# A change to a kernel

A Trainium2 kernel in raw Bass. Each change is traced through the code before it is run; then its result is given, and at the end why.

## The inputs

From the reference program:

~~~python
kernel_name = 'mk_seq_postln_d1_jaxref_r4_c2d5fe'
~~~

The reference program's inputs, by name, type and shape:

~~~text
L0_attn_x: float32 [16, 512, 256]
L0_attn_Wq: float32 [256, 256]
L0_attn_Wk: float32 [256, 256]
L0_attn_Wv: float32 [256, 256]
L0_attn_Wo: float32 [256, 256]
L0_ffn_k0: bool [512, 1024]
L0_ffn_k1: bool [1024, 1024]
L0_ffn_k2: bool [1024, 256]
L0_ffn_s0: float32 []
L0_ffn_s1: float32 []
L0_ffn_s2: float32 []
~~~

## The kernel

This version passes the check below. Parts that the changes do not touch are left out, as marked.

~~~python
from contextlib import ExitStack
import numpy as np
import concourse.bass as bass
from concourse import mybir
from concourse.alu_op_type import AluOpType as ALU
# ... lines 6 to 11 stand in the diff
H = 16
DH = D // H
C = T // P
G = D // P
PAIRS = P // (2 * DH)
F = 1024
FT = F // P
PHI_EPS = 1e-6
LN_EPS = 1e-5
CLAMP = 18.0
X_SCALE = 2.0 ** 11
# ... lines 23 to 37 stand in the diff
    ctx = ExitStack()
    with ctx:
        def sb(name, shape, dt=F32):
            return ctx.enter_context(nc.sbuf_tensor(name, shape, dt))
        def sem(name):
            return ctx.enter_context(nc.semaphore(name))
        def tally(name, per):
            return Tally(sem(name), per)
# ... lines 46 to 57 stand in the diff
        s_raw = sb("s_raw", [P, 3])
        s_neg = sb("s_neg", [P, 3])
# ... lines 60 to 63 left out
        out_scale = sb("out_scale", [P, 2])
        phi_eps = sb("phi_eps", [P, 1])
        consts = sb("consts", [P, 2])
        xt_sb = sb("xt_sb", [P, G, T])
        x_sb = sb("x_sb", [P, C, D])
# ... lines 69 to 83 stand in the diff
        mv1 = sb("mv1", [P, C, 2])
        rs1 = sb("rs1", [P, C, 2])
        x1 = sb("x1", [P, C, D])
        x1h = sb("x1h", [P, C, D], F16)
        x1l = sb("x1l", [P, C, D], F16)
        x1_keep = sb("x1_keep", [P, C, D])
# ... lines 90 to 100 stand in the diff
        att_ps = [bank("att_ps0"), bank("att_ps1")]
        s_ps = [bank("s_ps0"), bank("s_ps1")]
        h1_ps = ffn_ps + s_ps
        num_ps = bank("num_ps")
        kv_ps = bank("kv_ps")
        num_v = num_ps[:, 0:G * P].rearrange("p (g t) -> p g t", g=G)
        kv_v = kv_ps[:, 0:G * P].rearrange("p (g t) -> p g t", g=G)
        wk_in, wq_in, wvo_in = sem("wk_in"), sem("wq_in"), sem("wvo_in")
        const_in, k0_in, k1_in, k2_in = sem("const_in"), sem("k0_in"), sem("k1_in"), sem("k2_in")
        scal = sem("scal")
        lnc_ready = sem("lnc_ready")
        zeroed = sem("zeroed")
        w0_ready, w12_ready = sem("w0_ready"), sem("w12_ready")
        xt_in = tally("xt_in", 16)
        x_in = [tally(f"x_in{c}", 16) for c in range(C)]
        y_out = [tally(f"y_out{c}", 16) for c in range(C)]
        att_full = tally("att_full", ATT_JOBS)
        clamped = tally("clamped", 4)
        exped = tally("exped", 4)
# ... lines 120 to 131 stand in the diff
        den_ready = tally("den_ready", G)
        rden_ready = tally("rden_ready", C)
        attn_ready = tally("attn_ready", C)
        ln1_sum = tally("ln1_sum", C)
        ln1_step = tally("ln1_step", 2 * C)
# ... lines 137 to 141 left out
        x1_kept = tally("x1_kept", 1)
        x1t_ready = [tally(f"x1t_ready{i}", 1) for i in range(2)]
        high_ready = tally("high_ready", 2 * FT)
        low_ready = tally("low_ready", 2 * FT)
        ln2_sum = tally("ln2_sum", C)
# ... lines 147 to 157 stand in the diff
                sp.wait_ge(att_full.sem, att_full.at(b - 1, 6))
                load_x(b)
                for c in range(C):
                    sp.wait_ge(ln1_sum.sem, ln1_sum.at(b - 1, c + 1))
                    load_rows(b, c)
            def store(f):
                for c in range(C):
                    sp.wait_ge(y_ready.sem, y_ready.at(f, c + 1))
                    sp.dma_start(out_rows[f, :, c, :], y[:, c, :]).then_inc(y_out[c].sem, 16)
            sp.dma_start(wk[:], wk_t.rearrange("(g p) n -> p g n", p=P)).then_inc(wk_in, 16)
            load_x(0)
            sp.dma_start(wq[:], wq_t.rearrange("(g p) n -> p g n", p=P)).then_inc(wq_in, 16)
            sp.dma_start(wv[:], wv_t.rearrange("(g p) n -> p g n", p=P)).then_inc(wvo_in, 16)
# ... lines 171 to 183 stand in the diff
                sp.wait_ge(y_out[c].sem, y_out[c].at(B, 16))
        @block.tensor
        def _(pe):
            def att_bank(b, n, first=False):
                if n >= 12:
                    pe.wait_ge(ln1_sum.sem, ln1_sum.at(b, n - 11))
                elif n >= 10:
# ... lines 191 to 200 stand in the diff
            def hidden1_bank(f, m):
# ... lines 202 to 208 stand in the diff
            def ffn_bank(f, n):
                if n >= 4 + 2 * FT:
                    pe.wait_ge(ln2_sum.sem, ln2_sum.at(f, C + n - 3 - 2 * FT))
                elif n >= 4 + FT:
                    pe.wait_ge(low_ready.sem, low_ready.at(f, n - 3))
                elif n >= 2 + FT:
                    pe.wait_ge(low_ready.sem, low_ready.at(f, n - 5))
# ... lines 216 to 229 stand in the diff
                        mm = pe.matmul(ps[:, i * D:(i + 1) * D], xt_sb[:, d, c * P:(c + 1) * P], wv[:, d, :],
                                       start=(d == 0), stop=(d == G - 1))
                mm.then_inc(att_full.sem, 1)
            def transpose_k(b, n, chunks):
                ps = att_bank(b, n)
                pe.wait_ge(feat.sem, feat.at(b, 2))
                for i, c in enumerate(chunks):
                    for g in range(G):
# ... lines 238 to 260 stand in the diff
                    for g in range(G):
# ... lines 262 to 275 stand in the diff
                if c < C - 1:
                    pe.wait_ge(kt_ready.sem, kt_ready.at(b, c + 1))
                    for g in range(G):
                        v = vpad[:, c, g * PAIRS:(g + 1) * PAIRS, :].rearrange(
                            "p a (q e) -> p a q e", e=DH)[:, :, 0:4:3, :]
                        mm = pe.matmul(kv_v[:, g, :], k_tok[:, c, g * P:(g + 1) * P], v,
                                       start=(c == 0 and g == 0), stop=True, skip_group_check=True)
                    mm.then_inc(kv_full.sem, 1)
            def project_out(b, c):
                ps = att_bank(b, 10 + c)
                pe.wait_ge(attn_ready.sem, attn_ready.at(b, c + 1))
                for g in range(G):
                    mm = pe.matmul(ps[:, 0:D], attn[:, g, :], wo[:, g, :],
                                   start=(g == 0), stop=(g == G - 1))
                mm.then_inc(att_full.sem, 1)
            def transpose_x1(f, half):
                ps = ffn_bank(f, half)[:].bitcast(F16).rearrange("p (c h g t) -> p c h g t", c=2, h=2, g=G)
                pe.wait_ge(x1l_ready.sem, x1l_ready.at(f, 2 * half + 2))
                for i in range(2):
                    for h, part in enumerate((x1h, x1l)):
                        for g in range(G):
                            mm = pe.transpose(ps[:, i, h, g, :],
                                              part[:, 2 * half + i, g * P:(g + 1) * P], ident16[:])
                mm.then_inc(ffn_full.sem, 1)
            def hidden1(f, m):
                ps = hidden1_bank(f, m)
# ... lines 302 to 304 left out
                for d in range(G):
                    for h in range(2):
# ... lines 307 to 323 stand in the diff
                for d in range(FT):
                    if c == 0:
                        pe.wait_ge(low_ready.sem, low_ready.at(f, FT + d + 1))
                    for h in range(2):
                        mm = pe.matmul(ps[:, 0:D], h2[:, h, d, c * P:(c + 1) * P], w2[:, d, :],
                                       start=(d == 0 and h == 0), stop=(d == FT - 1 and h == 1))
                mm.then_inc(ffn_full.sem, 1)
            def step(b, f):
# ... lines 332 to 398 stand in the diff
            pe.wait_ge(w12_ready, 2 * FT)
            with pe.Fori(0, B - 1) as f:
                step(f + 1, f)
            step(None, B - 1)
        @block.scalar
        def _(act):
            def exp_log(b, n):
                s = soft[:, n % 2, :]
                act.wait_ge(clamped.sem, clamped.at(b, n + 1))
# ... lines 408 to 415 stand in the diff
                    of = att_ps[half][:, i * D:(i + 1) * D].rearrange("p (a q e) -> p a q e", q=2, e=DH)
                    act.activation(to, of, ACT.Copy).then_inc(v_ready.sem, 1)
            def keep_k(b, n, chunks):
                act.wait_ge(att_full.sem, att_full.at(b, n + 1))
                for i, c in enumerate(chunks):
                    act.activation(k_tok[:, c, :], att_ps[n % 2][:, i * D:(i + 1) * D],
                                   ACT.Copy).then_inc(kt_ready.sem, 1)
            def denominator(b, g):
                act.wait_ge(att_full.sem, att_full.at(b, 9 + g))
                act.activation(den[:, g, :], att_ps[g][:], ACT.Identity, bias=phi_eps[:]).then_inc(den_ready.sem, 1)
            def high_x1(b, c):
                act.wait_ge(x1_ready.sem, x1_ready.at(b, c + 1))
                act.activation(x1h[:, c, :], x1[:, c, :], ACT.Copy, scale=X_SCALE).then_inc(x1h_ready.sem, 1)
            def keep_x1(f):
                act.wait_ge(x1_ready.sem, x1_ready.at(f, C))
                act.wait_ge(ln2_sum.sem, ln2_sum.at(f, C))
                act.activation(x1_keep[:], x1[:], ACT.Copy).then_inc(x1_kept.sem, 1)
            def keep_x1t(f):
                act.wait_ge(ffn_full.sem, ffn_full.at(f, 1))
                act.activation(x1t[:, :, :, 0:2 * P].rearrange("p h g (c t) -> p c (h g) t", c=2),
                               ffn_ps[0][:].bitcast(F16).rearrange("p (c h t) -> p c h t", c=2, h=2 * G),
                               ACT.Copy).then_inc(x1t_ready[0].sem, 1)
            def high(f, layer, m):
                n = layer * FT + m
                act.wait_ge(ffn_full.sem, ffn_full.at(f, 2 + n + 1))
                to, of = ((h1, h1_ps[m % 4]), (h2, ffn_ps[m % 2]))[layer]
                act.activation(to[:, 0, m, :], of[:], ACT.Relu).then_inc(high_ready.sem, 1)
# ... lines 443 to 492 stand in the diff
                act.wait_ge(k2_in, 16)
                for d in range(FT):
                    act.activation(w1[:, d, :], k1_raw[:, d, :], ACT.Identity, bias=c1[:, 1:2],
                                   scale=c1[:, 0:1]).then_inc(w12_ready, 1)
# ... lines 497 to 503 stand in the diff
            act.dma_start(s_raw[:], s_in).then_inc(const_in, 16)
            act.sem_inc(x1_kept.sem, 1)
            act.sem_inc(ln2_sum.sem, C)
            for c in range(C):
                act.sem_inc(y_out[c].sem, 16)
# ... lines 509 to 511 left out
            with act.Fori(0, B - 1) as f:
                step(f + 1, f)
            step(None, B - 1)
# ... lines 515 to 521 stand in the diff
                dve.wait_ge(logged.sem, logged.at(b, n + 1))
                to = (kf, qf)[n // 2][:, n % 2, :]
# ... lines 524 to 545 stand in the diff
                                  ALU.mult).then_inc(kv_ready.sem, 1)
            def statistics(b, c, r, st, mv, step_):
                dve.bn_stats(st[:, 0:6], r[:, c, :]).then_inc(step_.sem, 1)
                dve.wait_ge(step_.sem, step_.at(b, 2 * c + 1))
                dve.tensor_copy(st[:, 6:7], st[:, 0:1])
                dve.bn_aggr(mv[:, c, :], st[:, 0:6]).then_inc(step_.sem, 1)
            def norm1(b, c):
                n = 10 + c
                dve.wait_ge(att_full.sem, att_full.at(b, n + 1))
# ... lines 555 to 559 left out
            def normalise1(b, c):
                dve.wait_ge(ln1_stat.sem, ln1_stat.at(b, 2 * c + 2))
                dve.wait_ge(x1_kept.sem, x1_kept.at(b, 1))
                dve.tensor_scalar(x1[:, c, :], r1[:, c, :], mv1[:, c, 0:1], rs1[:, c, 1:2], ALU.subtract,
# ... lines 564 to 571 stand in the diff
                dve.scalar_tensor_tensor(out=x1l[:, c, :], in0=x1[:, c, :], scalar=X_SCALE,
                                         in1=x1h[:, c, :], op0=ALU.mult,
                                         op1=ALU.subtract).then_inc(x1l_ready.sem, 1)
# ... lines 575 to 579 left out
            def low(f, layer, m):
                n = layer * FT + m
                to, of = ((h1, h1_ps[m % 4]), (h2, ffn_ps[m % 2]))[layer]
                dve.wait_ge(high_ready.sem, high_ready.at(f, n + 1))
                dve.scalar_tensor_tensor(out=to[:, 1, m, :], in0=of[:], scalar=0.0,
                                         in1=to[:, 0, m, :], op0=ALU.max,
                                         op1=ALU.subtract).then_inc(low_ready.sem, 1)
            def norm2(f, c):
# ... lines 588 to 675 stand in the diff
                for g in range(G):
                    dve.tensor_tensor(w0[:, g, :], k0_raw[:, g, :], k0_raw[:, G + g, :],
                                      ALU.subtract).then_inc(scal, 1)
                dve.wait_ge(scal, 10)
                for g in range(G):
                    dve.tensor_scalar(w0[:, g, :], w0[:, g, :], c0[:], None, ALU.mult).then_inc(w0_ready, 1)
            dve.sem_inc(s_done.sem, 2)
            dve.memset(phi_eps[:], PHI_EPS).then_inc(scal, 1)
            dve.memset(vpad[:], 0.0).then_inc(zeroed, 1)
            dve.wait_ge(const_in, CONST_IN)
            dve.tensor_scalar(s_neg[:], s_raw[:], 0.0, None, ALU.is_lt).then_inc(scal, 1)
            dve.wait_ge(scal, 2)
            dve.scalar_tensor_tensor(out=s_sign[:], in0=s_raw[:], scalar=0.0, in1=s_neg[:], op0=ALU.is_gt,
                                     op1=ALU.subtract).then_inc(scal, 1)
            dve.wait_ge(scal, 3)
            dve.tensor_tensor(s_abs[:], s_raw[:], s_sign[:], ALU.mult).then_inc(scal, 1)
            dve.tensor_scalar(c1[:, 0:1], s_sign[:, 1:2], 2 * H2_SCALE / H1_SCALE, None,
                              ALU.mult).then_inc(scal, 1)
            dve.tensor_scalar(c1[:, 1:2], s_sign[:, 1:2], -H2_SCALE / H1_SCALE, None,
                              ALU.mult).then_inc(scal, 1)
            dve.tensor_scalar(c0[:], s_sign[:, 0:1], 2 * H1_SCALE / X_SCALE, None, ALU.mult).then_inc(scal, 1)
            dve.tensor_copy(ident16[:], ident[:]).then_inc(scal, 1)
            dve.wait_ge(scal, 4)
            dve.tensor_scalar(out_scale[:, 0:1], s_abs[:, 0:1], s_abs[:, 1:2], 4.0 / H2_SCALE, ALU.mult,
                              ALU.mult).then_inc(w0_ready, 1)
            dve.wait_ge(w0_ready, 1)
            dve.tensor_scalar(out_scale[:, 1:2], out_scale[:, 0:1], s_raw[:, 2:3], None,
                              ALU.mult).then_inc(w0_ready, 1)
            step(0, None, first_weights)
            with dve.Fori(0, B - 1) as f:
                step(f + 1, f)
# ... lines 707 to 721 stand in the diff
                pool.wait_ge(stat.sem, stat.at(b, 2 * c + 1))
                pool.tensor_tensor(rs[:, c, 1:2], rs[:, c, 0:1], consts[:, 1:2], ALU.pow).then_inc(stat.sem, 1)
# ... lines 724 to 743 stand in the diff
            pool.wait_ge(const_in, CONST_IN)
            step(0, None)
            with pool.Fori(0, B - 1) as f:
                step(f + 1, f)
            step(None, B - 1)
def kernel(L0_attn_x, L0_attn_Wq, L0_attn_Wk, L0_attn_Wv, L0_attn_Wo, L0_ffn_k0, L0_ffn_k1, L0_ffn_k2,
# ... lines 750 to 754 left out
    arrays = {
# ... lines 756 to 761 left out
        "k0": np.ascontiguousarray(L0_ffn_k0),
        "k1": np.ascontiguousarray(L0_ffn_k1),
        "k2": np.ascontiguousarray(L0_ffn_k2),
        "s": np.ascontiguousarray(np.broadcast_to(
# ... lines 766 to 772 stand in the diff
    ins = [nc.dram_tensor(f"{n}_dram", a.shape, mybir.dt.from_np(a.dtype), kind="ExternalInput").ap()
           for n, a in arrays.items()]
    out = nc.dram_tensor("out_dram", (B, T, D), F32, kind="ExternalOutput").ap()
    layer_kernel(nc, *ins, out)
    r = run_bass_kernel_spmd(nc, [{f"{n}_dram": a for n, a in arrays.items()}], core_ids=[0])
    return r.results[0]["out_dram"]
~~~

## The check

Each version is built for the chip and then run in the instruction-level simulator with its race detector on. The run must end, and the outputs must be finite and agree with the reference within bounds. A version can fail by a data race, a semaphore race, a deadlock, NaN or inf, wrong values, a read of memory that it has not written, or a refusal by the build. The simulator fills memory that was never written with NaN and refuses most reads of bytes that still belong to an earlier tile.

## Change 1, to the kernel above

~~~diff
--- before.py
+++ after.py
@@ -6,6 +6,7 @@
 ACT = mybir.ActivationFunctionType
 F32 = mybir.dt.float32
 F16 = mybir.dt.float16
+F32R = mybir.dt.float32r
 U8 = mybir.dt.uint8
 P = 128
 B, T, D = 16, 512, 256
@@ -23,15 +24,16 @@
 H1_SCALE = 2.0 ** 6
 H2_SCALE = 2.0 ** -4
 ATT_JOBS = 14
+COMBOS = 4
+STACK_IN = 16 * 3 * PAIRS * COMBOS
 FFN_JOBS = 22
-CONST_IN = 5 * 16
+CONST_IN = 4 * 16
 class Tally:
     def __init__(self, sem, per_sequence):
         self.sem, self.per = sem, per_sequence
     def at(self, b, n):
         return b * self.per + n
-def layer_kernel(nc, x, x_t, wq_t, wk_t, wv_t, wo_t, k0, k1, k2, s_in, causal_in, blocks_in, parity_in,
-                 ident_in, out):
+def layer_kernel(nc, x, x_t, wq_t, wk_t, wv_t, wo_t, k0, k1, k2, s_in, causal_in, blocks_in, ident_in, out):
     x_rows = x.rearrange("b (c p) d -> b p c d", p=P)
     out_rows = out.rearrange("b (c p) d -> b p c d", p=P)
     xt_rows = x_t.rearrange("b (g p) t -> b p g t", p=P)
@@ -46,12 +48,8 @@
         wq, wk, wv, wo = (sb(n, [P, G, D]) for n in ("wq", "wk", "wv", "wo"))
         causal = sb("causal", [P, P])
         blocks = sb("blocks", [P, P])
-        parity = sb("parity", [P, 2])
         ident = sb("ident", [P, P])
         ident16 = sb("ident16", [P, P], F16)
-        k0_raw = sb("k0_raw", [P, 2 * G, F], U8)
-        k1_raw = sb("k1_raw", [P, FT, F], U8)
-        k2_raw = sb("k2_raw", [P, FT, D], U8)
         w0 = sb("w0", [P, G, F], F16)
         w1 = sb("w1", [P, FT, F], F16)
         w2 = sb("w2", [P, FT, D], F16)
@@ -69,15 +67,16 @@
         soft = sb("soft", [P, 2, T])
         qf = sb("qf", [P, G, T])
         kf = sb("kf", [P, G, T])
-        q_par = sb("q_par", [P, 2, G, T])
+        k_parts = sb("k_parts", [P, 2, G, T], F32R)
+        q_parts = sb("q_parts", [P, 2, G, T], F32R)
+        k_stack = sb("k_stack", [P, G, PAIRS, T], F32R)
+        q_stack = sb("q_stack", [P, G, PAIRS, 2, T], F32R)
         zc = sb("zc", [P, G, T])
-        qz = sb("qz", [P, G, T])
         vpad = sb("vpad", [P, C, H // 2, 4 * DH])
         k_tok = sb("k_tok", [P, C - 1, D])
-        s_sb = sb("s_sb", [P, PAIRS, 2 * G, P])
+        s_sb = sb("s_sb", [P, 4, 4, P])
         kv_sb = sb("kv_sb", [P, G, P])
         den = sb("den", [P, G, T])
-        rden = sb("rden", [P, G, T])
         attn = sb("attn", [P, G, P])
         r1 = sb("r1", [P, C, D])
         st1 = sb("st1", [P, 7])
@@ -90,11 +89,14 @@
         x1t = sb("x1t", [P, 2, G, T], F16)
         h1 = sb("h1", [P, 2, FT, T], F16)
         h2 = sb("h2", [P, 2, FT, T], F16)
-        r2 = sb("r2", [P, C, D])
+        raw = h2[:].bitcast(U8).rearrange("p h m t -> p (h m t)")
+        k0_raw = raw[:, 0:2 * G * F].rearrange("p (g n) -> p g n", n=F)
+        k1_raw = raw[:, 2 * G * F:(2 * G + FT) * F].rearrange("p (g n) -> p g n", n=F)
+        k2_raw = raw[:, (2 * G + FT) * F:(2 * G + FT) * F + FT * D].rearrange("p (g n) -> p g n", n=D)
+        y = sb("y", [P, C, D])
         st2 = sb("st2", [P, 7])
         mv2 = sb("mv2", [P, C, 2])
         rs2 = sb("rs2", [P, C, 2])
-        y = sb("y", [P, C, D])
         def bank(name):
             return ctx.enter_context(nc.psum_tensor(name, [P, 512], F32))
         ffn_ps = [bank("ffn_ps0"), bank("ffn_ps1")]
@@ -120,12 +122,14 @@
         logged = tally("logged", 4)
         feat = tally("feat", 4)
         scanned = tally("scanned", G)
-        q_split = tally("q_split", G)
+        high_part = tally("high_part", 2 * G)
+        low_part = tally("low_part", 2 * G)
+        stack_in = [tally(f"stack_in{g}", STACK_IN) for g in range(G)]
         qz_ready = tally("qz_ready", G)
         v_ready = tally("v_ready", C)
         kt_ready = tally("kt_ready", C - 1)
-        s_full = tally("s_full", C * PAIRS)
-        s_done = tally("s_done", C * PAIRS)
+        s_full = tally("s_full", 4 * C)
+        s_done = tally("s_done", 4 * C)
         num_full = tally("num_full", C)
         kv_full = tally("kv_full", C - 1)
         kv_ready = tally("kv_ready", C - 1)
@@ -147,11 +151,27 @@
         ln2_step = tally("ln2_step", 2 * C)
         ln2_stat = tally("ln2_stat", 2 * C)
         y_ready = tally("y_ready", C)
+        print("SBUF left", nc.sbuf_bytes_remaining)
         block = ctx.enter_context(nc.Block())
         @block.sync
         def _(sp):
             def load_x(b):
                 sp.dma_start(xt_sb[:], xt_rows[b]).then_inc(xt_in.sem, 16)
+            def stack(b):
+                for of_q in range(2):
+                    for g in range(G):
+                        sp.wait_ge(high_part.sem, high_part.at(b, 2 * of_q + g + 1))
+                        sp.wait_ge(low_part.sem, low_part.at(b, 2 * of_q + g + 1))
+                        for i, a in ((i, a) for i in range(COMBOS) for a in range(PAIRS)):
+                            to, of = 2 * DH * i, 2 * DH * a
+                            if not of_q:
+                                sp.dma_start(k_stack[to:to + 2 * DH, g, a, :].bitcast(F32),
+                                             k_parts[of:of + 2 * DH, i % 2, g, :].bitcast(F32)).then_inc(stack_in[g].sem, 16)
+                                continue
+                            for par in range(2):
+                                head = slice(of + DH * par, of + DH * (par + 1))
+                                sp.dma_start(q_stack[to + DH * par:to + DH * (par + 1), g, a, par, :].bitcast(F32),
+                                             q_parts[head, i // 2, g, :].bitcast(F32)).then_inc(stack_in[g].sem, 16)
             def load_rows(b, c):
                 sp.dma_start(x_sb[:, c, :], x_rows[b, :, c, :]).then_inc(x_in[c].sem, 16)
             def reload(b):
@@ -171,13 +191,17 @@
             sp.dma_start(wo[:], wo_t.rearrange("(g p) n -> p g n", p=P)).then_inc(wvo_in, 16)
             for c in range(C):
                 load_rows(0, c)
-            sp.dma_start(k0_raw[:], k0.rearrange("(g p) n -> p g n", p=P)).then_inc(k0_in, 16)
-            sp.dma_start(k1_raw[:], k1.rearrange("(g p) n -> p g n", p=P)).then_inc(k1_in, 16)
-            sp.dma_start(k2_raw[:], k2.rearrange("(g p) n -> p g n", p=P)).then_inc(k2_in, 16)
+            sp.dma_start(k0_raw, k0.rearrange("(g p) n -> p g n", p=P)).then_inc(k0_in, 16)
+            sp.dma_start(k1_raw, k1.rearrange("(g p) n -> p g n", p=P)).then_inc(k1_in, 16)
+            sp.dma_start(k2_raw, k2.rearrange("(g p) n -> p g n", p=P)).then_inc(k2_in, 16)
+            sp.wait_ge(zeroed, 2)
+            stack(0)
             reload(1)
             with sp.Fori(0, B - 2) as f:
+                stack(f + 1)
                 reload(f + 2)
                 store(f)
+            stack(B - 1)
             store(B - 2)
             store(B - 1)
             for c in range(C):
@@ -191,10 +215,10 @@
                     pe.wait_ge(den_ready.sem, den_ready.at(b, n - 9))
                 elif n >= 8:
                     pe.wait_ge(kt_ready.sem, kt_ready.at(b, n - 6))
-                elif n >= 4:
-                    pe.wait_ge(feat.sem, feat.at(b, n - 3))
+                elif n >= 6:
+                    pe.wait_ge(v_ready.sem, v_ready.at(b, 2 * (n - 5)))
                 elif n >= 2:
-                    pe.wait_ge(v_ready.sem, v_ready.at(b, 2 * (n - 1)))
+                    pe.wait_ge(feat.sem, feat.at(b, n - 1))
                 elif not first:
                     pe.wait_ge(ln1_sum.sem, ln1_sum.at(b - 1, C - 1 + n))
                 return att_ps[n % 2]
@@ -202,7 +226,7 @@
                 if m < 2:
                     pe.wait_ge(x1t_ready[m].sem, x1t_ready[m].at(f, 1))
                 elif m < 4:
-                    pe.wait_ge(s_done.sem, s_done.at(f, C * PAIRS + 2))
+                    pe.wait_ge(s_done.sem, s_done.at(f, 4 * C + 2))
                 else:
                     pe.wait_ge(low_ready.sem, low_ready.at(f, m - 3))
                 return h1_ps[m % 4]
@@ -216,14 +240,14 @@
                 else:
                     pe.wait_ge(ln2_sum.sem, ln2_sum.at(f, C - 1 + n))
                 return ffn_ps[n % 2]
-            def project(b, n, w, g):
-                ps = att_bank(b, n)
+            def project(b, n, w, g, first=False):
+                ps = att_bank(b, n, first)
                 for d in range(G):
                     mm = pe.matmul(ps[:], w[:, d, g * P:(g + 1) * P], xt_sb[:, d, :],
                                    start=(d == 0), stop=(d == G - 1))
                 mm.then_inc(att_full.sem, 1)
-            def project_v(b, half, first):
-                ps = att_bank(b, half, first)
+            def project_v(b, half):
+                ps = att_bank(b, 4 + half)
                 for i in range(2):
                     c = 2 * half + i
                     for d in range(G):
@@ -238,23 +262,25 @@
                         mm = pe.transpose(ps[:, i * D + g * P:i * D + (g + 1) * P],
                                           kf[:, g, c * P:(c + 1) * P], ident[:])
                 mm.then_inc(att_full.sem, 1)
-            def scores(b, f, c, a):
-                n = c * PAIRS + a
+            def scores(b, f, c, job):
+                n = c * 4 + job
                 if n >= 2:
                     pe.wait_ge(s_done.sem, s_done.at(b, n + 1))
                 elif f is not None:
                     pe.wait_ge(low_ready.sem, low_ready.at(f, FT - 1 + n))
-                pe.wait_ge(q_split.sem, q_split.at(b, G))
-                ps = s_ps[a % 2]
-                rows = slice(2 * DH * a, 2 * DH * (a + 1))
-                for g in range(G):
-                    mm = pe.matmul(ps[:, g * 2 * P:(g + 1) * 2 * P], kf[rows, g, c * P:(c + 1) * P],
-                                   q_par[rows, :, g, c * P:(c + 1) * P], start=True, stop=True)
+                g = job // 2
+                if c == 0:
+                    pe.wait_ge(stack_in[g].sem, stack_in[g].at(b, STACK_IN))
+                for i in range(2):
+                    a = 2 * (job % 2) + i
+                    mm = pe.matmul(s_ps[job % 2][:, i * 2 * P:(i + 1) * 2 * P],
+                                   k_stack[:, g, a, c * P:(c + 1) * P],
+                                   q_stack[:, g, a, :, c * P:(c + 1) * P], start=True, stop=True)
                 mm.then_inc(s_full.sem, 1)
             def denominator(b, n, g):
                 ps = att_bank(b, n)
                 pe.wait_ge(qz_ready.sem, qz_ready.at(b, g + 1))
-                pe.matmul(ps[:], blocks[:], qz[:, g, :], start=True, stop=True).then_inc(att_full.sem, 1)
+                pe.matmul(ps[:], blocks[:], zc[:, g, :], start=True, stop=True).then_inc(att_full.sem, 1)
             def weigh(b, c):
                 if c > 0:
                     pe.wait_ge(kv_ready.sem, kv_ready.at(b, c))
@@ -262,14 +288,14 @@
                         pe.matmul(num_v[:, g, :], kv_sb[:, g, :], qf[:, g, c * P:(c + 1) * P],
                                   start=(g == 0), stop=False, skip_group_check=True)
                 pe.wait_ge(v_ready.sem, v_ready.at(b, c + 1))
-                pe.wait_ge(s_done.sem, s_done.at(b, (c + 1) * PAIRS + 2))
+                pe.wait_ge(s_done.sem, s_done.at(b, 4 * (c + 1) + 2))
                 for g in range(G):
                     for par in range(2):
                         for a in range(PAIRS):
                             pair = g * PAIRS + a
                             mm = pe.matmul(num_v[2 * DH * a:2 * DH * (a + 1), g, :],
                                            vpad[:, c, pair, par * 2 * DH:(par + 1) * 2 * DH],
-                                           s_sb[:, a, 2 * g + par, :],
+                                           s_sb[:, 2 * g + a // 2, 2 * (a % 2) + par, :],
                                            start=(c == 0 and g == 0 and par == 0), stop=(par == 1),
                                            skip_group_check=True)
                 mm.then_inc(num_full.sem, 1)
@@ -307,17 +333,17 @@
                         mm = pe.matmul(ps[:], w0[:, d, m * P:(m + 1) * P], x1t[:, h, d, :],
                                        start=(d == 0 and h == 0), stop=(d == G - 1 and h == 1))
                 mm.then_inc(ffn_full.sem, 1)
-            def hidden2(f, m, part=None):
+            def hidden2(f, m, start=0, stop=FT):
                 ps = ffn_ps[m % 2]
-                if part != 1:
+                if start == 0:
                     ffn_bank(f, 2 + FT + m)
-                for d in range(FT) if part is None else range(part * FT // 2, (part + 1) * FT // 2):
+                for d in range(start, stop):
                     if m == 0:
                         pe.wait_ge(low_ready.sem, low_ready.at(f, d + 1))
                     for h in range(2):
                         mm = pe.matmul(ps[:], w1[:, d, m * P:(m + 1) * P], h1[:, h, d, :],
                                        start=(d == 0 and h == 0), stop=(d == FT - 1 and h == 1))
-                if part != 0:
+                if stop == FT:
                     mm.then_inc(ffn_full.sem, 1)
             def ffn_out(f, c):
                 ps = ffn_bank(f, 2 + 2 * FT + c)
@@ -332,67 +358,76 @@
                 att, ffn = b is not None, f is not None
                 if att:
                     pe.wait_ge(xt_in.sem, xt_in.at(b, 16))
-                    project_v(b, 0, not ffn)
-                    project_v(b, 1, not ffn)
+                    project(b, 0, wk, 0, not ffn)
                 if ffn:
                     transpose_x1(f, 0)
                     transpose_x1(f, 1)
                 if att:
-                    project(b, 2, wk, 0)
+                    project(b, 1, wk, 1, not ffn)
                 if ffn:
                     hidden1(f, 0)
                 if att:
-                    project(b, 3, wk, 1)
+                    project(b, 2, wq, 0)
                 if ffn:
                     hidden1(f, 1)
                     hidden1(f, 2)
                 if att:
-                    project(b, 4, wq, 0)
+                    project(b, 3, wq, 1)
                 if ffn:
                     hidden1(f, 3)
+                if att:
+                    project_v(b, 0)
+                if ffn:
                     hidden1(f, 4)
-                if att:
-                    project(b, 5, wq, 1)
-                if ffn:
                     hidden1(f, 5)
                 if att:
-                    transpose_k(b, 6, (0, 1))
+                    project_v(b, 1)
                 if ffn:
                     hidden1(f, 6)
                     hidden1(f, 7)
-                if att:
+                    hidden2(f, 0)
+                if att:
+                    transpose_k(b, 6, (0, 1))
                     transpose_k(b, 7, (2,))
                 if ffn:
-                    hidden2(f, 0)
+                    hidden2(f, 1)
+                if att:
+                    denominator(b, 8, 0)
+                    denominator(b, 9, 1)
+                if ffn:
+                    hidden2(f, 2)
+                    hidden2(f, 3)
+                if att:
+                    scores(b, f, 0, 0)
+                    scores(b, f, 0, 1)
                 for c in range(C):
-                    last = c == C - 1
-                    if att:
-                        scores(b, f, c, 0)
-                        scores(b, f, c, 1)
                     if ffn:
-                        hidden2(f, 1 + 2 * c)
-                    if att and c == 0:
-                        denominator(b, 8, 0)
-                        denominator(b, 9, 1)
+                        hidden2(f, 4 + c, 0, 3)
                     if att:
                         scores(b, f, c, 2)
                         scores(b, f, c, 3)
                     if ffn:
-                        ffn_out(f, 0) if last else hidden2(f, 2 + 2 * c, 0)
+                        hidden2(f, 4 + c, 3, 6)
                     if att:
                         weigh(b, c)
+                        if c < C - 1:
+                            scores(b, f, c + 1, 0)
+                            scores(b, f, c + 1, 1)
                     if ffn:
-                        ffn_out(f, 1) if last else hidden2(f, 2 + 2 * c, 1)
+                        hidden2(f, 4 + c, 6, FT)
+                    if ffn and c == C - 1:
+                        ffn_out(f, 0)
                     if att:
                         project_out(b, c)
                 if ffn:
+                    ffn_out(f, 1)
                     ffn_out(f, 2)
                     ffn_out(f, 3)
+            pe.wait_ge(wvo_in, 32)
             pe.wait_ge(wk_in, 16)
             pe.wait_ge(wq_in, 16)
-            pe.wait_ge(wvo_in, 32)
             pe.wait_ge(const_in, CONST_IN)
-            pe.wait_ge(zeroed, 1)
+            pe.wait_ge(zeroed, 2)
             step(0, None)
             pe.wait_ge(scal, 8)
             pe.wait_ge(w0_ready, 2 + G)
@@ -408,8 +443,12 @@
                 act.activation(s, s, ACT.Exp).then_inc(exped.sem, 1)
                 act.wait_ge(exped.sem, exped.at(b, n + 1))
                 act.activation(s, s, ACT.Ln, bias=1.0).then_inc(logged.sem, 1)
+            def high_features(b, n):
+                act.wait_ge(feat.sem, feat.at(b, n + 1))
+                to, of = ((k_parts, kf), (q_parts, qf))[n // 2]
+                act.activation(to[:, 0, n % 2, :], of[:, n % 2, :], ACT.Copy).then_inc(high_part.sem, 1)
             def pad_v(b, half):
-                act.wait_ge(att_full.sem, att_full.at(b, half + 1))
+                act.wait_ge(att_full.sem, att_full.at(b, 4 + half + 1))
                 for i in range(2):
                     c = 2 * half + i
                     to = vpad[:, c, :, :].rearrange("p a (q e) -> p a q e", e=DH)[:, :, 0:4:3, :]
@@ -443,50 +482,57 @@
             def step(b, f, prepare=lambda: None):
                 att, ffn = b is not None, f is not None
                 if att:
-                    pad_v(b, 0)
-                    pad_v(b, 1)
+                    exp_log(b, 0)
                 if ffn:
                     keep_x1t(f)
-                    keep_x1(f)
-                if att:
-                    exp_log(b, 0)
+                if att:
+                    exp_log(b, 1)
+                    high_features(b, 0)
                 if ffn:
                     high(f, 0, 0)
                 if att:
-                    exp_log(b, 1)
+                    exp_log(b, 2)
+                    high_features(b, 1)
                 if ffn:
                     high(f, 0, 1)
                     high(f, 0, 2)
                 if att:
-                    exp_log(b, 2)
+                    exp_log(b, 3)
+                    high_features(b, 2)
                 if ffn:
                     high(f, 0, 3)
+                if att:
+                    high_features(b, 3)
+                    pad_v(b, 0)
+                if ffn:
                     high(f, 0, 4)
-                if att:
-                    exp_log(b, 3)
-                if ffn:
                     high(f, 0, 5)
                 if att:
-                    keep_k(b, 6, (0, 1))
+                    pad_v(b, 1)
                 if ffn:
                     high(f, 0, 6)
                     high(f, 0, 7)
-                if att:
+                    keep_x1(f)
+                    high(f, 1, 0)
+                if att:
+                    keep_k(b, 6, (0, 1))
                     keep_k(b, 7, (2,))
+                if ffn:
+                    high(f, 1, 1)
+                if att:
+                    denominator(b, 0)
+                    denominator(b, 1)
+                if ffn:
+                    high(f, 1, 2)
+                    high(f, 1, 3)
                 prepare()
-                if ffn:
-                    high(f, 1, 0)
                 for c in range(C):
-                    last = c == C - 1
+                    if att and c > 0:
+                        high_x1(b, c - 1)
                     if ffn:
-                        high(f, 1, 1 + 2 * c)
-                    if att and c == 0:
-                        denominator(b, 0)
-                        denominator(b, 1)
-                    if ffn and not last:
-                        high(f, 1, 2 + 2 * c)
-                    if att:
-                        high_x1(b, c)
+                        high(f, 1, 4 + c)
+                if att:
+                    high_x1(b, C - 1)
             def signs():
                 act.wait_ge(scal, 6)
                 act.wait_ge(k1_in, 16)
@@ -497,7 +543,6 @@
                 for d in range(FT):
                     act.activation(w2[:, d, :], k2_raw[:, d, :], ACT.Copy, bias=-1.0,
                                    scale=2.0).then_inc(w12_ready, 1)
-            act.dma_start(parity[:], parity_in).then_inc(const_in, 16)
             act.dma_start(causal[:], causal_in).then_inc(const_in, 16)
             act.dma_start(blocks[:], blocks_in).then_inc(const_in, 16)
             act.dma_start(ident[:], ident_in).then_inc(const_in, 16)
@@ -515,7 +560,7 @@
         @block.vector
         def _(dve):
             def clamp(b, n):
-                dve.wait_ge(att_full.sem, att_full.at(b, 2 + n + 1))
+                dve.wait_ge(att_full.sem, att_full.at(b, n + 1))
                 dve.tensor_scalar(soft[:, n % 2, :], att_ps[n % 2][:], CLAMP, None,
                                   ALU.min).then_inc(clamped.sem, 1)
             def features(b, n):
@@ -524,22 +569,23 @@
                 dve.scalar_tensor_tensor(out=to, in0=soft[:, n % 2, :], scalar=PHI_EPS,
                                          in1=att_ps[n % 2][:], op0=ALU.add, op1=ALU.max).then_inc(feat.sem, 1)
             def prefix(b, g):
+                dve.wait_ge(feat.sem, feat.at(b, g + 1))
                 dve.tensor_tensor_scan(out=zc[:, g, :], data0=kf[:, g, :], data1=kf[:, g, :], initial=0.0,
                                        op0=ALU.add, op1=ALU.bypass).then_inc(scanned.sem, 1)
-            def mask_scores(b, c, a):
-                n = c * PAIRS + a
+            def mask_scores(b, c, job):
+                n = c * 4 + job
                 dve.wait_ge(s_full.sem, s_full.at(b, n + 1))
-                dve.tensor_tensor(s_sb[:, a, :, :], s_ps[a % 2][:].rearrange("p (h t) -> p h t", t=P),
-                                  causal[:].unsqueeze(1).to_broadcast([P, 2 * G, P]),
+                dve.tensor_tensor(s_sb[:, job, :, :], s_ps[job % 2][:].rearrange("p (h t) -> p h t", t=P),
+                                  causal[:].unsqueeze(1).to_broadcast([P, 4, P]),
                                   ALU.mult).then_inc(s_done.sem, 1)
             def invert(b, c):
                 dve.wait_ge(den_ready.sem, den_ready.at(b, G))
-                dve.reciprocal(rden[:, :, c * P:(c + 1) * P],
+                dve.reciprocal(den[:, :, c * P:(c + 1) * P],
                                den[:, :, c * P:(c + 1) * P]).then_inc(rden_ready.sem, 1)
             def divide(b, c):
                 dve.wait_ge(rden_ready.sem, rden_ready.at(b, c + 1))
                 dve.wait_ge(num_full.sem, num_full.at(b, c + 1))
-                dve.tensor_tensor(attn[:], num_v, rden[:, :, c * P:(c + 1) * P], ALU.mult).then_inc(attn_ready.sem, 1)
+                dve.tensor_tensor(attn[:], num_v, den[:, :, c * P:(c + 1) * P], ALU.mult).then_inc(attn_ready.sem, 1)
             def keep_state(b, c):
                 dve.wait_ge(kv_full.sem, kv_full.at(b, c + 1))
                 dve.tensor_tensor(kv_sb[:], kv_v, blocks[:].unsqueeze(1).to_broadcast([P, G, P]),
@@ -564,8 +610,7 @@
                                   ALU.mult).then_inc(x1_ready.sem, 1)
             def normalise2(f, c):
                 dve.wait_ge(ln2_stat.sem, ln2_stat.at(f, 2 * c + 2))
-                dve.wait_ge(y_out[c].sem, y_out[c].at(f, 16))
-                dve.tensor_scalar(y[:, c, :], r2[:, c, :], mv2[:, c, 0:1], rs2[:, c, 1:2], ALU.subtract,
+                dve.tensor_scalar(y[:, c, :], y[:, c, :], mv2[:, c, 0:1], rs2[:, c, 1:2], ALU.subtract,
                                   ALU.mult).then_inc(y_ready.sem, 1)
             def low_x1(b, c):
                 dve.wait_ge(x1h_ready.sem, x1h_ready.at(b, c + 1))
@@ -588,88 +633,92 @@
                 n = c
                 dve.wait_ge(ffn_full.sem, ffn_full.at(f, 2 + 2 * FT + c + 1))
                 dve.wait_ge(x1_kept.sem, x1_kept.at(f, 2))
-                dve.scalar_tensor_tensor(out=r2[:, c, :], in0=ffn_ps[n % 2][:, 0:D], scalar=out_scale[:, 1:2],
+                dve.wait_ge(y_out[c].sem, y_out[c].at(f, 16))
+                dve.scalar_tensor_tensor(out=y[:, c, :], in0=ffn_ps[n % 2][:, 0:D], scalar=out_scale[:, 1:2],
                                          in1=x1_keep[:, c, :], op0=ALU.mult,
                                          op1=ALU.add).then_inc(ln2_sum.sem, 1)
                 dve.wait_ge(ln2_sum.sem, ln2_sum.at(f, C + c + 1))
-                statistics(f, c, r2, st2, mv2, ln2_step)
+                statistics(f, c, y, st2, mv2, ln2_step)
             def step(b, f, prepare=lambda: None):
                 att, ffn = b is not None, f is not None
+                if att:
+                    clamp(b, 0)
                 if ffn:
                     keep_x1t(f)
-                if att:
-                    clamp(b, 0)
-                if ffn:
-                    low(f, 0, 0)
                 if att:
                     features(b, 0)
                     clamp(b, 1)
+                    prefix(b, 0)
+                if ffn:
+                    low(f, 0, 0)
+                if att:
+                    features(b, 1)
+                    clamp(b, 2)
                 if ffn:
                     low(f, 0, 1)
                 if att:
-                    features(b, 1)
+                    features(b, 2)
                 if ffn:
                     low(f, 0, 2)
-                if att:
-                    clamp(b, 2)
-                    prefix(b, 0)
-                if ffn:
-                    low(f, 0, 3)
-                if att:
-                    features(b, 2)
-                if ffn:
-                    low(f, 0, 4)
                 if att:
                     clamp(b, 3)
                     prefix(b, 1)
                 if ffn:
-                    low(f, 0, 5)
+                    low(f, 0, 3)
                 if att:
                     features(b, 3)
                 if ffn:
-                    low(f, 0, 6)
-                    low(f, 0, 7)
+                    for m in range(4, FT):
+                        low(f, 0, m)
                     low(f, 1, 0)
+                    low(f, 1, 1)
                 prepare()
+                if att:
+                    invert(b, 0)
+                    invert(b, 1)
+                if ffn:
+                    low(f, 1, 2)
+                if att:
+                    invert(b, 2)
+                    invert(b, 3)
+                if ffn:
+                    low(f, 1, 3)
+                if att:
+                    mask_scores(b, 0, 0)
+                    mask_scores(b, 0, 1)
                 for c in range(C):
                     last = c == C - 1
                     if att:
-                        mask_scores(b, c, 0)
+                        mask_scores(b, c, 2)
                         if c > 0:
                             normalise1(b, c - 1)
-                        mask_scores(b, c, 1)
+                        mask_scores(b, c, 3)
                         if c > 0:
                             low_x1(b, c - 1)
+                        divide(b, c)
+                        if not last:
+                            keep_state(b, c)
+                            mask_scores(b, c + 1, 0)
+                            mask_scores(b, c + 1, 1)
                     if ffn:
-                        low(f, 1, 1 + 2 * c)
-                    if att:
-                        mask_scores(b, c, 2)
-                        mask_scores(b, c, 3)
-                        invert(b, c)
+                        low(f, 1, 4 + c)
                     if ffn and last:
                         norm2(f, 0)
                     if att:
-                        divide(b, c)
-                        if not last:
-                            keep_state(b, c)
-                    if ffn and last:
-                        norm2(f, 1)
-                        normalise2(f, 0)
-                    if ffn and not last:
-                        low(f, 1, 2 + 2 * c)
-                    if att:
                         norm1(b, c)
                 if ffn:
+                    norm2(f, 1)
+                if att:
+                    normalise1(b, C - 1)
+                if ffn:
+                    normalise2(f, 0)
+                if att:
+                    low_x1(b, C - 1)
+                if ffn:
+                    norm2(f, 2)
                     normalise2(f, 1)
-                    norm2(f, 2)
-                if att:
-                    normalise1(b, C - 1)
-                if ffn:
                     norm2(f, 3)
                     normalise2(f, 2)
-                if att:
-                    low_x1(b, C - 1)
-                if ffn:
                     normalise2(f, 3)
             def first_weights():
                 dve.wait_ge(k0_in, 16)
@@ -707,15 +756,15 @@
             step(None, B - 1)
         @block.gpsimd
         def _(pool):
-            def split_q(b, g):
-                pool.wait_ge(feat.sem, feat.at(b, 3 + g))
-                for par in range(2):
-                    op = pool.tensor_tensor(q_par[:, par, g, :], qf[:, g, :],
-                                            parity[:, par:par + 1].to_broadcast([P, T]), ALU.mult)
-                op.then_inc(q_split.sem, 1)
+            def low_features(b, n):
+                pool.wait_ge(high_part.sem, high_part.at(b, n + 1))
+                to, of = ((k_parts, kf), (q_parts, qf))[n // 2]
+                g = n % 2
+                pool.tensor_tensor(to[:, 1, g, :], of[:, g, :], to[:, 0, g, :].bitcast(F32),
+                                   ALU.subtract).then_inc(low_part.sem, 1)
             def times_prefix(b, g):
                 pool.wait_ge(scanned.sem, scanned.at(b, g + 1))
-                pool.tensor_tensor(qz[:, g, :], qf[:, g, :], zc[:, g, :], ALU.mult).then_inc(qz_ready.sem, 1)
+                pool.tensor_tensor(zc[:, g, :], qf[:, g, :], zc[:, g, :], ALU.mult).then_inc(qz_ready.sem, 1)
             def inverse_std(b, c, mv, rs, step_, stat):
                 pool.wait_ge(step_.sem, step_.at(b, 2 * c + 2))
                 pool.tensor_tensor(rs[:, c, 0:1], mv[:, c, 1:2], consts[:, 0:1], ALU.add).then_inc(stat.sem, 1)
@@ -724,20 +773,20 @@
             def step(b, f):
                 att, ffn = b is not None, f is not None
                 if att:
-                    split_q(b, 0)
+                    for n in range(2 * G):
+                        low_features(b, n)
                     times_prefix(b, 0)
-                    split_q(b, 1)
                     times_prefix(b, 1)
                     for c in range(C - 1):
                         inverse_std(b, c, mv1, rs1, ln1_step, ln1_stat)
                 if ffn:
                     inverse_std(f, 0, mv2, rs2, ln2_step, ln2_stat)
-                    inverse_std(f, 1, mv2, rs2, ln2_step, ln2_stat)
                 if att:
                     inverse_std(b, C - 1, mv1, rs1, ln1_step, ln1_stat)
                 if ffn:
-                    inverse_std(f, 2, mv2, rs2, ln2_step, ln2_stat)
-                    inverse_std(f, 3, mv2, rs2, ln2_step, ln2_stat)
+                    for c in range(1, C):
+                        inverse_std(f, c, mv2, rs2, ln2_step, ln2_stat)
+            pool.memset(q_stack[:].bitcast(F32), 0.0).then_inc(zeroed, 1)
             pool.memset(consts[:, 0:1], LN_EPS)
             pool.memset(consts[:, 1:2], -0.5).then_inc(lnc_ready, 1)
             pool.wait_ge(lnc_ready, 1)
@@ -766,7 +815,6 @@
             np.stack([np.asarray(L0_ffn_s0), np.asarray(L0_ffn_s1), np.asarray(L0_ffn_s2)])[None, :], (P, 3))),
         "causal": (p[:, None] <= p[None, :]).astype(np.float32),
         "blocks": (p[:, None] // DH == p[None, :] // DH).astype(np.float32),
-        "parity": (p[:, None] // DH % 2 == np.arange(2)[None, :]).astype(np.float32),
         "ident": np.eye(P, dtype=np.float32),
     }
     nc = bacc.Bacc("TRN2", target_bir_lowering=False, num_devices=1)
~~~

### Trace

1. Hunks in order.
 - Constants: `F32R`, `STACK_IN`, `CONST_IN` 5*16 to 4*16; parity input dropped.
 - Buffers: raw k0/k1/k2 become views of `h2`; `q_par`, `qz`, `rden`, `r2` go; `k_parts`, `q_parts`, `k_stack`, `q_stack` come; `y` takes over `r2`.
 - Tallies: `q_split` goes; `high_part`, `low_part`, `stack_in` come; `s_full`/`s_done` count 4*C.
 - SP: `stack(b)`, 96 copies per sequence, before each reload.
 - PE: projections reordered k, q, v; `scores` contracts 128 stacked rows; `denominator` reads `zc`; the interleave changes.
 - ACT: `high_features`, `pad_v` on jobs 4 and 5, `keep_x1` later.
 - DVE: in-place `invert` and `normalise2`, new order.
 - Pool: `low_features`, in-place `times_prefix`, `q_stack` memset.

2. Space. Bytes per partition: weights wq..wo 8192; causal, blocks, ident, ident16 1792; w0, w1, w2 24576; xt_sb and x_sb 8192; soft, qf, kf 12288; parts 8192+8192; stacks 16384+32768; zc 4096; vpad 8192; k_tok 3072; s_sb 8192; kv_sb 1024; den 4096; attn 1024; r1 4096; x1, x1h, x1l, x1_keep 12288; x1t 4096; h1 and h2 32768; y 4096. The sum is 207616, plus a few hundred bytes of statistics and scalars (lines 60 to 63 are unseen; `s_sign`, `s_abs`, `c0`, `c1` must be declared somewhere unprinted). The Trainium skill's SBUF page gives about 208 KiB usable, 212992. About 4.7 KiB remain.

3. Does the raw alias fit and retire in time? Raw bytes are 4096+8192+2048 = 14336 inside h2's 16384. The first h2 write is `high(0, 1, 0)` on ACT, needing ffn_full from PE, and PE has passed `pe.wait_ge(w0_ready, 2 + G)` and `pe.wait_ge(w12_ready, 2 * FT)`. Every raw reader is finished by then.

4. Constants. The parity DMA is removed; causal, blocks, ident and s_raw leave 4*16, matching `CONST_IN`. `zeroed` now has one DVE and one Pool increment; PE and SP wait for 2, so both are needed. ACT lines 509 to 511 are unseen. `pad_v` is ordered behind the memset anyway: PE waits `zeroed` before job 0, and `pad_v` waits att_full.

5. att_ps banks. Job 2 waits feat 1, job 3 feat 2, job 4 feat 3, job 5 feat 4: features(n-2) is the last reader of that bank. Job 6 waits v_ready 2 and job 7 v_ready 4, both halves of `pad_v`. Jobs 8 and 9 wait kt_ready 2 and 3. Jobs 0 and 1 wait ln1_sum 3 and 4 of b-1. `pad_v` reads att_ps[half] and (4+half)%2 = half. Consistent.

6. Stack counts. PAIRS = 128/32 = 4. Per g: 16 k copies and 32 q copies, 48*16 = 768 = 16*3*4*4. Can PE pass early with many DMAs sharing a semaphore? It waits for the full 768 per sequence, so no partial subset meets it. For b+1, copies wait high_part(b+1), which needs feat, which needs att_full(b+1,1), issued on PE after the last scores(b). PE matmuls complete in program order, so k_stack, q_stack and both parts buffers are free for reuse. At b=15 the target is 16*768 = 12288.

7. Who writes each stack byte? k_stack: four 32-row combos per (g,a), all rows and T. q_stack: par 0 rows to..to+15, par 1 rows to+16..to+31; the remainder is the Pool memset, and SP waits `zeroed` 2 before copying. Combos use k part i%2 and q part i//2, so the sum is (kh+kl)(qh+ql), with the other head's rows zero. The copies have F32 on both sides by bitcast, so no cast falls on the SP queue. The matmul has F32R on both operands, 256 columns into half a bank. ACT and Pool write the F32R parts. The Trainium skill does not say whether a copy through an F32 view must count as rounded for such an operand; that remains a build question with no printed line against it.

8. Scores and masks. Initial s_done is 2; n=2 waits 3, meaning mask 0 done; n=15 waits 16, mask 13. Bank job%2 matches n%2. n=0 and 1 wait low_ready 7 and 8, the readers of h1_ps[2] and [3] for m=6 and 7. `weigh` reads `s_sb[:, 2*g + a//2, 2*(a%2)+par]`, exactly where job 2g+a//2, matmul a%2 and par land. Mask (c+1,0) overwrites s_sb only after `divide(b, c)` waits num_full c+1.

9. In-place buffers. `times_prefix` writes zc after scanned; PE reads after qz_ready; `prefix(b+1)` follows clamp(b+1,0), whose att_full lies behind the denominators of b. `invert` waits den_ready 2 and `divide` waits rden_ready; ACT rewrites den only behind jobs 8 and 9 of the next b. `y`: norm2 now carries the y_out wait, f*16+16, before overwriting; normalise2 waits ln2_stat from Pool.

10. Deadlock, a middle step. DVE: clamp0, x1t, features0 (ACT exp_log0 is first), clamp1 (PE k1 after transposes), low 0,0; PE q0 needs feat 1; ACT high(0,1) needs feat 2 for high_features1, already given. low(0,3) needs ACT exp_log3 and high_features2: clamp3 and feat 3 precede it on DVE. low(0,4) needs high_features3 and pad_v0: feat 4 precedes it. hidden1(4) to (7) need low 1 to 4. transpose_k, denominators and qz need only Pool, whose four low_features depend on feat. `invert` stands before low(1,2), and PE denominators stand before hidden2(2). No cycle so far.

11. Chunk loop. For c=0: PE hidden2(4) third, scores 2 and 3, third, weigh, scores(1,0) and (1,1), last third, project_out. hidden2(4) waits low_ready 11, low(1,2), done earlier. DVE mask 2, 3, divide, keep_state, mask(1,0), (1,1), low(1,4), norm1 follows the same order. ACT high_x1(c-1) precedes high(1,4+c); normalise1(c-1) sits between masks 2 and 3, before low. At c=3, ffn_out(0) needs low(1,7), ahead of norm2(f,0). Pool's order b0..b2, f0, b3, f1..f3 follows DVE's.

12. SP: stack(f+1), reload(f+2), store(f). norm2(f) needs store(f-1), issued in the preceding trip. x_t for f+1 was reloaded before stack(f+1). Last trips: stack(15), store(14), store(15). No cycle.

13. `keep_x1` later: normalise1(b,0) waits x1_kept.at(b,1) and comes after it; norm2(f) waits f+2. x1h reuse by high_x1 stands behind ffn_full counts past both transposes.

14. The riskiest new access is PE reading q_stack and k_stack written by shared-semaphore copies; `pe.wait_ge(stack_in[g].sem, stack_in[g].at(b, STACK_IN))` closes it. Remaining doubt lies in the F32R operand rules and the 4.7 KiB margin, both at build. The forecast is a pass.

Verdict before the run: it passes the check (chance of passing: 72 in 100).

### Result

The version passed the check.

## Why change 1 passed

A near version failed with a data race:

~~~text
RaceCondition: Single-core race (core 0)
READ(kf) without proper synchronization with prior op WRITE(kf) which is DVE instruction #13, but this READ is only synchronized with DVE instructions through #12.
Prior Instruction I-1869 : DVE TensorScalarPtr wait:S[logged]>=1 out=[dt.float32@kf_set:[[1024, 128], [1, 512]]] in=[dt.float32@soft_set:[[1024, 128], [1, 512]], 0.000001, dt.float32@att_ps0_set:[[512, 128], [1, 512]]] op0=AluOpType.add reverse0=False op1=AluOpType.max reverse1=False apply_transpose=False is_tensor_scalar_addr=False is_scalar_tensor_tensor=True is_tensor_tensor_scan=False negate_second_output=False  update:S[feat]++1
[cut]
~~~

From that version to this one:

~~~diff
--- before.py
+++ after.py
@@ -570,4 +570,5 @@
                                          in1=att_ps[n % 2][:], op0=ALU.add, op1=ALU.max).then_inc(feat.sem, 1)
             def prefix(b, g):
+                dve.wait_ge(feat.sem, feat.at(b, g + 1))
                 dve.tensor_tensor_scan(out=zc[:, g, :], data0=kf[:, g, :], data1=kf[:, g, :], initial=0.0,
                                        op0=ALU.add, op1=ALU.bypass).then_inc(scanned.sem, 1)
~~~

The easiest place to break is `prefix(b, 0)`. DVE writes `kf[:, 0, :]` in `features(b, 0)`, runs `clamp(b, 1)`, then scans those bytes. The added `dve.wait_ge(feat.sem, feat.at(b, g + 1))` orders the scan after the write.

The near version lacks only that line. Its message names the prior `WRITE(kf)`, a write from `soft_set` and `att_ps0_set` that increments `feat`: `features` with n = 0. The printed lines do not name the reader. Every other printed read of `kf` waits on `feat`, directly or through `high_part`, and the one line that differs stands before the scan, so the reader is the scan.

The old kernel had no such wait. There `clamp(b, 2)` stood before the scan and waited att_full 5; PE job 4 had waited feat 1, so the order came through PE. Now `clamp(b, 1)` waits att_full 2, and job 1 waits on no feat. The second scan is still covered: `clamp(b, 3)` waits att_full 4, and job 3 waits feat 2.

The rule, from the message: a DVE read needs a synchronised path to the earlier DVE write of the same bytes. The Trainium skill's VectorE page says the DRAIN does not make a same-engine read-after-write safe, but that one intervening DVE op removed the measured staleness. `clamp(b, 1)` intervenes, so page and message differ on the near version; its chip result is not run.

The trace in hindsight. The forecast was right, but the deciding place was never examined. Step 1 reduces the DVE changes to "in-place `invert` and `normalise2`, new order", and step 10 goes from features0 and clamp1 to low 0,0 without the scan or its new wait. Step 14 names the stack copies as riskiest.

Step 10 is false in "transpose_k, denominators and qz need only Pool": the `transpose_k` jobs wait v_ready 2 and 4 and feat 2, and denominator jobs 8 and 9 also wait kt_ready 2 and 3. No cycle follows.

The other recounted numbers hold, among them 207616 bytes and 768 per stack semaphore. The pass settles the F32R operand and space doubts for the build. Step 2 rests partly on the left-out scalar declarations.

To carry over. When same-engine work is moved earlier, find which wait ordered its read after the earlier write, including one through another engine's job, and check that the new position still has one.
